# Moving the row-maxima DMAs from the sync engine's queue to the scalar engine's queue, and reordering the waits of the query stacking

A Trainium2 kernel in raw Bass, reviewed for correctness before it was run.

## The reference

~~~python
import numpy as np
import jax
import jax.numpy as jnp
def _softmax(x, axis=-1):
    return jax.nn.softmax(x, axis=axis)
def _gelu(x):
    return jax.nn.gelu(x, approximate=True)
def _silu(x):
    return jax.nn.silu(x)
def _sigmoid(x):
    return jax.nn.sigmoid(x)
def _layernorm(x, axis=-1, eps=1e-05):
    m = jnp.mean(x, axis=axis, keepdims=True)
    v = jnp.var(x, axis=axis, keepdims=True)
    return (x - m) / jnp.sqrt(v + eps)
def _scatter_add(tgt, idx, src, axis=0):
    return tgt.at[idx].add(src)
def _segment_sum(src, seg, n):
    return jax.ops.segment_sum(src, seg, n)
kernel_name = 'mk_seq_postln_d1_jaxref_r8_047b36'
def setup_inputs(seed: int=0):
    np.random.seed(seed)
    _w = jnp.asarray
    def _L0_attn_setup():
        import jax, jax.numpy as jnp
        import numpy as np
        B, T, C = (4, 256, 128)
        NH = 16
        HS = C // NH
        key = jax.random.key(seed)
        k1, k2, k3, k4, k5 = jax.random.split(key, 5)
        s_in = 1.0 / np.sqrt(C)
        x = jax.random.normal(k1, (B, T, C), dtype=jnp.float32)
        w_attn = jax.random.normal(k2, (C, 3 * C), dtype=jnp.float32) * s_in
        b_attn = jnp.zeros((3 * C,), dtype=jnp.float32)
        w_proj = jax.random.normal(k3, (C, C), dtype=jnp.float32) * s_in
        b_proj = jnp.zeros((C,), dtype=jnp.float32)
        return {'x': x, 'w_attn': w_attn, 'b_attn': b_attn, 'w_proj': w_proj, 'b_proj': b_proj}
    _L0_attn_in = _L0_attn_setup()
    def _L0_ffn_setup():
        import jax, jax.numpy as jnp
        import numpy as np
        DIM = 128
        def _reference_tuple_inner(x, W_r, W_k, W_v, mu_r, mu_k):
            B, T, C = x.shape
            x_prev = jnp.concatenate([jnp.zeros((B, 1, C), x.dtype), x[:, :-1, :]], axis=1)
            xr = mu_r * x + (1.0 - mu_r) * x_prev
            xk = mu_k * x + (1.0 - mu_k) * x_prev
            r = jax.nn.sigmoid(jnp.einsum('btc,dc->btd', xr, W_r))
            k = jnp.einsum('btc,dc->btd', xk, W_k)
            k_act = jnp.square(jax.nn.relu(k))
            out = r * jnp.einsum('btc,dc->btd', k_act, W_v)
            new_state = x[:, -1, :]
            return (out, new_state)
        key = jax.random.key(seed)
        ks = jax.random.split(key, 6)
        B, T, C = (8, 256, DIM)
        x = jax.random.normal(ks[0], (B, T, C), dtype=jnp.float32)
        s = 1.0 / np.sqrt(C)
        W_r = jax.random.uniform(ks[1], (C, C), jnp.float32, -s, s)
        W_k = jax.random.uniform(ks[2], (C, C), jnp.float32, -s, s)
        W_v = jax.random.uniform(ks[3], (C, C), jnp.float32, -s, s)
        mu_r = jax.random.uniform(ks[4], (C,), jnp.float32)
        mu_k = jax.random.uniform(ks[5], (C,), jnp.float32)
        return {'x': x, 'W_r': W_r, 'W_k': W_k, 'W_v': W_v, 'mu_r': mu_r, 'mu_k': mu_k}
    _L0_ffn_in = _L0_ffn_setup()
    _d = {'L0_attn_x': _L0_attn_in['x'], 'L0_attn_w_attn': _L0_attn_in['w_attn'], 'L0_attn_b_attn': _L0_attn_in['b_attn'], 'L0_attn_w_proj': _L0_attn_in['w_proj'], 'L0_attn_b_proj': _L0_attn_in['b_proj'], 'L0_ffn_W_r': _L0_ffn_in['W_r'], 'L0_ffn_W_k': _L0_ffn_in['W_k'], 'L0_ffn_W_v': _L0_ffn_in['W_v'], 'L0_ffn_mu_r': _L0_ffn_in['mu_r'], 'L0_ffn_mu_k': _L0_ffn_in['mu_k']}
    _x0 = _d['L0_attn_x']
    _d['L0_attn_x'] = jax.random.normal(jax.random.fold_in(jax.random.key(seed), 1), (8, 512, 128), dtype=_x0.dtype)
    del _x0
    return _d
def reference(L0_attn_x, L0_attn_w_attn, L0_attn_b_attn, L0_attn_w_proj, L0_attn_b_proj, L0_ffn_W_r, L0_ffn_W_k, L0_ffn_W_v, L0_ffn_mu_r, L0_ffn_mu_k):
    def _L0_attn_ref(x, w_attn, b_attn, w_proj, b_proj):
        import jax, jax.numpy as jnp
        import numpy as np
        B, T, C = (4, 256, 128)
        NH = 16
        HS = C // NH
        Bsz, Tlen, Cdim = x.shape
        qkv = x @ w_attn + b_attn
        q, k, v = jnp.split(qkv, 3, axis=2)
        def heads(t):
            return t.reshape(Bsz, Tlen, NH, HS).transpose(0, 2, 1, 3)
        q, k, v = (heads(q), heads(k), heads(v))
        scale = 1.0 / np.sqrt(HS).astype(np.float32)
        att = jnp.einsum('bhqd,bhkd->bhqk', q, k) * scale
        causal = jnp.tril(jnp.ones((Tlen, Tlen), dtype=bool))
        att = jnp.where(causal, att, -jnp.inf)
        att = jax.nn.softmax(att, axis=-1)
        y = jnp.einsum('bhqk,bhkd->bhqd', att, v)
        y = y.transpose(0, 2, 1, 3).reshape(Bsz, Tlen, Cdim)
        return y @ w_proj + b_proj
    def _L0_ffn_ref(x, W_r, W_k, W_v, mu_r, mu_k):
        import jax, jax.numpy as jnp
        import numpy as np
        DIM = 128
        def _reference_tuple_inner(x, W_r, W_k, W_v, mu_r, mu_k):
            B, T, C = x.shape
            x_prev = jnp.concatenate([jnp.zeros((B, 1, C), x.dtype), x[:, :-1, :]], axis=1)
            xr = mu_r * x + (1.0 - mu_r) * x_prev
            xk = mu_k * x + (1.0 - mu_k) * x_prev
            r = jax.nn.sigmoid(jnp.einsum('btc,dc->btd', xr, W_r))
            k = jnp.einsum('btc,dc->btd', xk, W_k)
            k_act = jnp.square(jax.nn.relu(k))
            out = r * jnp.einsum('btc,dc->btd', k_act, W_v)
            new_state = x[:, -1, :]
            return (out, new_state)
        return _reference_tuple_inner(x, W_r, W_k, W_v, mu_r, mu_k)[0]
    x = L0_attn_x
    x = _layernorm(x + _L0_attn_ref(x, L0_attn_w_attn, L0_attn_b_attn, L0_attn_w_proj, L0_attn_b_proj), axis=-1)
    x = _layernorm(x + _L0_ffn_ref(x, L0_ffn_W_r, L0_ffn_W_k, L0_ffn_W_v, L0_ffn_mu_r, L0_ffn_mu_k), axis=-1)
    return x
_drawn_inputs = setup_inputs
def setup_inputs(seed=0):
    import zlib
    import numpy as np
    out = dict(_drawn_inputs(seed))
    spreads = {'L0_attn_b_attn': (0.0, 0.1), 'L0_attn_b_proj': (0.0, 0.1)}
    factors = {'L0_ffn_W_r': 3.02, 'L0_ffn_mu_r': 6.064}
    for name, (base, spread) in spreads.items():
        noise = np.random.default_rng([zlib.crc32(name.encode()), seed]).standard_normal(out[name].shape)
        drawn = base * np.exp(spread * noise) if base else spread * noise
        out[name] = jnp.asarray(drawn.astype(out[name].dtype))
    for name, factor in factors.items():
        out[name] = (out[name] * factor).astype(out[name].dtype)
    return out
~~~

## The kernel before

This version passed the check below.

Parts that the change does not touch are left out, as marked.

~~~python
from contextlib import ExitStack
import concourse.bass as bass
from concourse import mybir
F32 = mybir.dt.float32
BF16 = mybir.dt.bfloat16
U32 = mybir.dt.uint32
ALU = mybir.AluOpType
ACT = mybir.ActivationFunctionType
P = 128
NB, T, C = 8, 512, 128
NH = 16
HD = C // NH
NT = T // P
HG = 4
SLOTS = NH // HG
SCALE = float(HD) ** -0.5
EPS = 1e-5
LOWEST = -3.4e38
MASKED = -1e30
Q_PARTS = (0, 0, 0, 1, 1, 2)
K_PARTS = (0, 1, 2, 0, 1, 0)
MAX_ROW = len(Q_PARTS) * HD
PAIRS = SLOTS // 2
VW = 32
PCOL = (0, 512, 1024, 896)
PW = 1280
EX_PAIR = ([(0, 1), (0, 3)], [(1, 0)], [(0, 0)], [(0, 2), (1, 2)], [(1, 1), (1, 3)])
MX_PAIR = ([(0, 2)], [(0, 3)], [(1, 3)], [(0, 0), (1, 0)], [(1, 2)], [(0, 1), (1, 1)])
EX_FILLS = [[(2 * p + h, t) for h, t in fill] for p in range(HG // 2) for fill in EX_PAIR]
MX_FILLS = [[(2 * p + h, t) for h, t in fill] for p in range(HG // 2) for fill in MX_PAIR]
EX_UNITS, MX_UNITS = len(EX_FILLS), len(MX_FILLS)
STEPS = MX_UNITS
NO_EX = (7, 8)
EX_AT = {step: u for u, step in enumerate(s for s in range(STEPS) if s not in NO_EX)}
PV_AT = {1: 0, 3: 1, 7: 2, 9: 3}
PE_AT = {"maxT0": 2, "xT": 4, "q": 7, "k": 10, "Y1": 12, "maxT1": 16, "ynT": 17, "proj": 20, "v": 23, "maxT2": 26,
         "x1T": 30, "Y0": 35, "kT": 38, "maxT3": 41, "r": 42, "kv": 44}
ACT_AT = {"maxT0": 2, "xT": 4, "q": 6, "sums1": 9, "k": 11, "q_mid": 12, "k_mid": 15, "maxT1": 16, "ynT": 16, "norm2":
          20, "norm2b": 23, "v": 25, "maxT2": 26, "share0": 31, "share1": 32, "sums0": 33, "share2": 36, "share3": 37,
          "kT": 38, "maxT3": 40, "r": 41}
DVE_AT = {"aggregates2": 0, "q": 10, "Y1": 11, "k": 12, "add1": 20, "stats1": 22, "stats1b": 22, "aggregates1": 23,
          "norm1b": 26, "norm1": 27, "Y0": 35, "gated": 44, "add2": 46, "stats2": 47, "stats2b": 47}
POOL_AT = {"deviations2": 0, "residual": 1, "q_low": 2, "k_low": 3, "deviations1": 6, "mix1": 7, "mix0": 9, "squares":
           9}
MX_BANKS = 3
EX_BANKS = 2
def head_of(g, h):
    return h * SLOTS + g
SHARED_ORDER = sorted(PE_AT, key=PE_AT.get)
HEAD_ORDER = "xT q k v wT bp maxT3".split()
TAIL_ORDER = ["Y1"]
SHARED_BANK = dict.fromkeys("maxT0 xT q Y1 maxT1 proj v maxT2 Y0 kT maxT3 kv wT".split(), 0) | \
    dict.fromkeys("k ynT x1T r bp".split(), 1)
def shared_uses():
# ... lines 55 to 58 left out
    for b in range(NB):
        for name in SHARED_ORDER:
            prev_missing = b == 0 and name in ("Y1", "ynT", "proj", "x1T", "kT", "r", "kv")
            next_missing = b == NB - 1 and name in ("xT", "q", "k", "v", "maxT3")
            if not (prev_missing or next_missing):
                n[SHARED_BANK[name]] += 1
# ... lines 65 to 69 left out
SHARED_USES = shared_uses()
LOOP_FROM, LOOP_TO = 2, 6
def shared_use(name, b):
    if isinstance(b, int):
        return SHARED_USES[b, name]
    first = SHARED_USES[LOOP_FROM, name]
    per = SHARED_USES[LOOP_FROM + 1, name] - first
    return (b - LOOP_FROM) * per + first
def wait(eng, sem, value):
    if not isinstance(value, int) or value > 0:
# ... lines 80 to 84 left out
def block_kernel(nc, x, w_attn, b_attn, w_proj, b_proj, W_r, W_k, W_v, mu_r, mu_k, out):
    with ExitStack() as ctx:
        def sb(name, shape, dt=F32):
            return ctx.enter_context(nc.sbuf_tensor(name, shape, dt))
        def sem(name):
            return ctx.enter_context(nc.semaphore(name))
# ... lines 91 to 112 left out
        xT = sb("xT", [P, T])
        q_part = sb("q_part", [P, 3, T], BF16)
        k_part = sb("k_part", [P, 3, T], BF16)
        q_rest = sb("q_rest", [P, T])
        k_rest = sb("k_rest", [P, T])
        q_st = [sb(f"q_st{i}", [P, NH, T], BF16) for i in range(2)]
        k_st = [sb(f"k_st{i}", [P, NH, T], BF16) for i in range(2)]
        vals = [sb(f"vals{i}", [P, NT, NH, VW]) for i in range(2)]
        yn = sb("yn", [P, NT, C])
# ... lines 122 to 141 left out
        m_part = sb("m_part", [P, NT, 2, HG], BF16)
        m_rows = sb("m_rows", [2 * HG, T], BF16)
        probs = [sb(f"probs{i}", [P, HG, PW]) for i in range(2)]
        yT = sb("yT", [P, T])
        rden = sb("rden", [P, NT, HG, 2])
        def bank_of(name):
            return ctx.enter_context(nc.psum_tensor(name, [P, T], F32))
# ... lines 149 to 159 left out
        ones_stacked = [sem(f"ones_stacked{i}") for i in range(2)]
        q_stacked, k_stacked = sem("q_stacked"), sem("k_stacked")
        rows_stacked = sem("rows_stacked")
        mx_full, mx_read = sem("mx_full"), sem("mx_read")
        ex_full, exp_done = sem("ex_full"), sem("exp_done")
# ... lines 165 to 168 left out
        sh_read = [sem(f"sh_read{i}") for i in range(2)]
        high = [sem("q_high"), sem("k_high")]
        mid = [sem("q_mid"), sem("k_mid")]
        low = [sem("q_low"), sem("k_low")]
        xres_ready = sem("xres_ready")
        bn = [sem("bn1"), sem("bn2")]
# ... lines 175 to 185 left out
        relu_half = sem("relu_half")
        kact_half, r_half, gate_half = sem("kact_half"), sem("r_half"), sem("gate_half")
        kv_half, gated_half, h2_half = sem("kv_half"), sem("gated_half"), sem("h2_half")
        passed_v, passed_g, passed_s = sem("passed_v"), sem("passed_g"), sem("passed_s")
        x_d = x.rearrange("b (t p) c -> b p t c", p=P)
        out_d = out.rearrange("b (t p) c -> b p t c", p=P)
        Q_DMAS = 16 * (len(Q_PARTS) + 1)
        K_DMAS = 16 * len(K_PARTS)
        def fixed(b):
            return isinstance(b, int)
        def has_prev(b):
            return not fixed(b) or b >= 1
        def has_next(b):
            return not fixed(b) or b <= NB - 2
        def exists(b, g):
            return not fixed(b) or 0 <= SLOTS * b + g < NB * SLOTS
        def over_sequences(eng, body):
            for b in range(LOOP_FROM):
                body(b, b % 2)
            with eng.Fori(LOOP_FROM // 2, LOOP_TO // 2) as i:
                for par in range(2):
                    body(i * 2 + par, par)
            for b in range(LOOP_TO, NB):
                body(b, b % 2)
        def ex_bank(b, g, u):
            deep = fixed(b) and b == NB - 1 and g >= SLOTS - 2
            banks = ex_ps + mx_ps if deep else ex_ps
            before = EX_BANKS if deep and g == SLOTS - 2 and u < EX_BANKS else len(banks)
            return banks[u % len(banks)], before
        def wait_full(eng, name, b):
            i = SHARED_BANK[name]
            wait(eng, sh_full[i], shared_use(name, b))
            return sh_ps[i], sh_read[i]
        def wait_read(eng, name, b):
            wait(eng, sh_read[SHARED_BANK[name]], shared_use(name, b))
        ynT_ps = x1T_ps = kv_ps = [mx_ps[0], ex_ps[0]]
        proj_ps = kT_ps = [mx_ps[1], ex_ps[1]]
        r_ps = [mx_ps[2], pv_ps]
        HALF = T // 2
        half_tiles = lambda half: range(half * NT // 2, (half + 1) * NT // 2)
        half_cols = lambda half: slice(half * HALF, (half + 1) * HALF)
        in_bank = lambda t: slice(t * P % HALF, t * P % HALF + P)
        block = ctx.enter_context(nc.Block())
        @block.sync
        def _(sp):
            def stack(which, part, b, par):
                if part == 0:
                    wait_apart(sp, exp_done, (b - 1) * (SLOTS * EX_UNITS), passed_s)
                if which == 0 and part == 0:
                    sp.dma_start(q_st[par][MAX_ROW:MAX_ROW + 2, :, :], zero_b[:, :]).then_inc(q_stacked, 16)
                st, part_of, sem_of = ((q_st[par], q_part, q_stacked), (k_st[par], k_part, k_stacked))[which]
                wait(sp, (high, mid, low)[part][which], b + 1)
                for band, band_part in enumerate((Q_PARTS, K_PARTS)[which]):
                    if band_part == part:
                        sp.dma_start(st[band * HD:(band + 1) * HD, :, :], part_of[:, part, :]).then_inc(sem_of, 16)
            def stack_maxima(b, par, g, step_b, name):
                wait_read(sp, name, step_b)
                first = head_of(g, 0)
                sp.dma_start(q_st[par][MAX_ROW:MAX_ROW + 2, first::SLOTS, :],
                             m_rows[:, :]).then_inc(rows_stacked, 16)
            def store(b):
                wait(sp, o_done, b * NT + NT)
                sp.dma_start(out_d[b], o_sb[:, :, :]).then_inc(stored, 16)
            sp.dma_start(x_in[0][:, :, :], x_d[0]).then_inc(xin_loaded[0], 16)
            sp.dma_start(w_in[:, :], w_attn).then_inc(w_in_loaded, 16)
            sp.dma_start(b_q[:, :], b_attn[0:C].rearrange("(h d a) -> d h a", d=HD, a=1),
                         allow_slow_non_contiguous=True).then_inc(b_qk_loaded, 16)
            sp.dma_start(b_k[:, :], b_attn[C:2 * C].rearrange("(h d a) -> d h a", d=HD, a=1),
                         allow_slow_non_contiguous=True).then_inc(b_qk_loaded, 16)
            for w, wd in enumerate((W_r, W_k, W_v)):
                sp.dma_start(w_ffn[:, w, :], wd).then_inc(w_loaded, 16)
            sp.dma_start(w_o[:, :], w_proj).then_inc(w_loaded, 16)
            sp.dma_start(b_v[:, :], b_attn[2 * C:3 * C].rearrange("(p a) -> p a", a=1)).then_inc(vecs_loaded, 16)
            sp.dma_start(b_o[:, :], b_proj.partition_broadcast(P)).then_inc(vecs_loaded, 16)
            for i, m in enumerate((mu_r, mu_k)):
                sp.dma_start(mu[i][:, :], m.rearrange("(p a) -> p a", a=1)).then_inc(vecs_loaded, 16)
            sp.wait_ge(consts_g, 5)
            sp.dma_start(k_st[0][MAX_ROW:MAX_ROW + 2, :, :], neg_one[:, :]).then_inc(ones_stacked[0], 16)
            sp.wait_ge(consts_v, 4)
            for part in range(3):
                for which in range(2):
                    stack(which, part, 0, 0)
            sp.dma_start(x_in[1][:, :, :], x_d[1]).then_inc(xin_loaded[1], 16)
            sp.wait_ge(consts_g, 11)
            sp.dma_start(k_st[1][MAX_ROW:MAX_ROW + 2, :, :], neg_one[:, :]).then_inc(ones_stacked[1], 16)
            sp.wait_ge(consts_v, 8)
            stack_maxima(0, 0, 0, -1, "maxT3")
            def body(b, par):
                for g in range(SLOTS):
                    if g == 0:
                        if not fixed(b) or b >= 2:
                            wait_read(sp, "proj", b - 1)
                        sp.dma_start(x_res[par][:, :, :], x_d[b]).then_inc(xres_loaded[par], 16)
                    if exists(b, g + 1):
                        if g < SLOTS - 1:
                            stack_maxima(b, par, g + 1, b, f"maxT{g}")
                        else:
                            stack_maxima(b + 1, 1 - par, 0, b, f"maxT{g}")
                    if g == 0 and has_next(b):
                        for part in range(2):
                            for which in range(2):
                                stack(which, part, b + 1, 1 - par)
                    elif g == 1 and has_next(b):
                        for which in range(2):
                            stack(which, 2, b + 1, 1 - par)
                    if g == 2 and (not fixed(b) or b >= 2):
                        store(b - 2)
                    if g == 3 and (not fixed(b) or b + 2 < NB):
                        wait_read(sp, "xT", b - 1)
                        sp.dma_start(x_in[par][:, :, :], x_d[b + 2]).then_inc(xin_loaded[par], 16)
            over_sequences(sp, body)
            store(NB - 2)
            for half in range(2):
                tiles = half_tiles(half)
                sp.wait_ge(o_done, (NB - 1) * NT + tiles.stop)
                sp.dma_start(out_d[NB - 1][:, tiles.start:tiles.stop, :], o_sb[:, tiles.start:tiles.stop, :]
                             ).then_inc(stored, 16)
            sp.wait_ge(stored, 16 * (NB + 1))
        @block.tensor
        def _(pe):
            mm = pe.matmul
            def bank(name, b):
                i = SHARED_BANK[name]
                wait(pe, sh_read[i], shared_use(name, b) - 1)
                return sh_ps[i], sh_full[i]
            def transpose4(name, b, src):
                ps, full = bank(name, b)
                for t in range(NT):
                    last = pe.transpose(ps[:, t * P:(t + 1) * P], src(t), ident[:, :])
                last.then_inc(full, 1)
            def product4(name, b, lhs, rhs):
                ps, full = bank(name, b)
                for t in range(NT):
                    last = mm(ps[:, t * P:(t + 1) * P], lhs[:, t * P:(t + 1) * P], rhs, start=True, stop=True)
                last.then_inc(full, 1)
            def product(name, b, lhs, rhs):
                ps, full = bank(name, b)
                mm(ps[:, :], lhs, rhs, start=True, stop=True).then_inc(full, 1)
            def x_transposed(step_b, b, par):
                wait(pe, xin_loaded[par], (b // 2 + 1) * 16 if fixed(b) else (b - par) * 8 + 16)
                transpose4("xT", step_b, lambda t: x_in[par][:, t, :])
            def queries(step_b):
                wait_read(pe, "xT", step_b)
                product("q", step_b, w_q[:, :], xT[:, :])
            def keys(step_b):
                product("k", step_b, w_k[:, :], xT[:, :])
            def values(step_b):
                product4("v", step_b, xT, w_in[:, 2 * C:3 * C])
            def maxima(b, par, g, u):
                if g == 0 and u == 0:
                    wait(pe, q_stacked, b * Q_DMAS + Q_DMAS)
                    wait(pe, k_stacked, b * K_DMAS + K_DMAS)
                wait(pe, mx_read, b * (SLOTS * MX_UNITS) + (g * MX_UNITS + u - MX_BANKS + 1))
                ps, at = mx_ps[u % MX_BANKS], 0
                for h, t in MX_FILLS[u]:
                    n, hd = (t + 1) * P, head_of(g, h)
                    last = mm(ps[:, at:at + n], q_st[par][:, hd, t * P:(t + 1) * P], k_st[par][:, hd, 0:n],
                              start=True, stop=True)
                    at += n
                last.then_inc(mx_full, 1)
            def logits(b, par, g, u):
                if u == 0:
                    wait(pe, rows_stacked, b * (SLOTS * 16) + (g * 16 + 16))
                (ps, before), at = ex_bank(b, g, u), 0
                wait(pe, exp_done, b * (SLOTS * EX_UNITS) + (g * EX_UNITS + u - before + 1))
                if ps in mx_ps:
                    wait(pe, mx_read, NB * SLOTS * MX_UNITS)
                for h, t in EX_FILLS[u]:
                    n, hd = T - t * P, head_of(g, h)
                    last = mm(ps[:, at:at + n], k_st[par][:, hd, t * P:(t + 1) * P], q_st[par][:, hd, t * P:T],
                              start=True, stop=True)
                    at += n
# ... lines 358 to 365 left out
            def weighted_values(b, par, g, t):
                wait(pe, causal, b * (SLOTS * 2 * NT) + (g * 2 * NT + NT + t + 1))
                if t == 0 and g % 2 == 0:
                    wait(pe, yT_done, b * PAIRS + g // 2)
                if t == 0 and g == 0:
                    wait_read(pe, "v", b - 1)
                for h in range(HG):
                    last = mm(pv_ps[h * VW:(h + 1) * VW, t * P:T], vals[par][:, t, head_of(g, h), :],
                              probs[g % 2][:, h, PCOL[t]:PCOL[t] + T - t * P],
                              start=(t == 0 and g % 2 == 0), stop=(t == NT - 1 and g % 2 == 1),
                              skip_group_check=True)
                if t == NT - 1:
# ... lines 378 to 417 left out
            for u in range(MX_UNITS):
                maxima(0, 0, 1, u)
                if u == 3:
                    max_transposed("maxT3", -1, 0, 0)
            pe.wait_ge(ones_stacked[1], 16)
            def body(b, par):
                for g in range(SLOTS):
                    for step in range(STEPS):
                        if step in EX_AT:
                            logits(b, par, g, EX_AT[step])
                        if exists(b, g + 2):
                            if g < 2:
                                maxima(b, par, g + 2, step)
                            else:
                                maxima(b + 1, 1 - par, g - 2, step)
                        if step in PV_AT and exists(b, g - 1):
                            if g:
                                weighted_values(b, par, g - 1, PV_AT[step])
                            else:
                                weighted_values(b - 1, 1 - par, SLOTS - 1, PV_AT[step])
                        at = g * STEPS + step
                        if at == PE_AT[f"maxT{g}"] and exists(b, g + 1):
                            max_transposed(f"maxT{g}", b, b, g + 1)
                        if at == PE_AT["Y0"]:
                            back_to_rows("Y0", b, b, 0)
# ... lines 443 to 474 left out
                    last = pe.transpose(ynT_ps[half][:, in_bank(t)], yn[:, t, :], ident[:, :])
                last.then_inc(ynT_half, 1)
            for half in range(2):
                pe.wait_ge(ynT_copied, half + 1)
                for t in half_tiles(half):
                    last = mm(proj_ps[half][:, in_bank(t)], ynT[:, t * P:(t + 1) * P], w_o[:, :], start=True, stop=True)
                last.then_inc(proj_half, 1)
            for half in range(2):
                pe.wait_ge(x1_done, last_b * NT + half_tiles(half).stop)
                for t in half_tiles(half):
                    last = pe.transpose(x1T_ps[half][:, in_bank(t)], x1[:, t, :], ident[:, :])
                last.then_inc(x1T_half, 1)
            for half in range(2):
                cols = half_cols(half)
                pe.wait_ge(mixed_half, 2 * half + 1)
                mm(kT_ps[half][:, 0:HALF], w_ffnT[:, 1, :], mixT[1][:, cols], start=True, stop=True
                   ).then_inc(kT_half, 1)
                pe.wait_ge(mixed_half, 2 * half + 2)
                for t in half_tiles(half):
                    last = mm(r_ps[half][:, in_bank(t)], mixT[0][:, t * P:(t + 1) * P], w_ffnT[:, 0, :],
                              start=True, stop=True)
                last.then_inc(r_half, 1)
            for half in range(2):
                pe.wait_ge(kact_half, half + 1)
                for t in half_tiles(half):
                    last = mm(kv_ps[half][:, in_bank(t)], kact[:, t * P:(t + 1) * P], w_ffnT[:, 2, :],
                              start=True, stop=True)
                last.then_inc(kv_half, 1)
        @block.scalar
        def _(act):
            def copy(name, b, dst, cols=T):
                ps, read = wait_full(act, name, b)
                act.activation(dst, ps[0:dst.shape[0], 0:cols], ACT.Copy).then_inc(read, 1)
            def exps(b, g, u):
                if u == 0:
                    wait(act, pv_done, b * SLOTS + (g - 1))
                wait(act, ex_full, b * (SLOTS * EX_UNITS) + (g * EX_UNITS + u + 1))
                src = ex_bank(b, g, u)[0][:, :]
                (h, t), *more = EX_FILLS[u]
                if (h + 1, t) in more:
                    src = src.rearrange("p (h q) -> p h q", h=2)
                    dst = probs[g % 2][:, h:h + 2, PCOL[t]:PCOL[t] + T - t * P]
                else:
                    dst = probs[g % 2][:, h, PCOL[t]:PCOL[t] + T]
                act.activation(dst, src, ACT.Exp, scale=SCALE).then_inc(exp_done, 1)
            def max_rows(name, step_b, n):
                wait(act, rows_stacked, n * 16)
                copy(name, step_b, m_rows[:, :])
            def sums(b, j):
                wait(act, pv_done, b * SLOTS + (2 * j + 2))
                if j == 1:
                    wait_full(act, "Y0", b)
                elif has_prev(b):
                    wait_full(act, "Y1", b)
                act.activation(yT[:, :], pv_ps[:, :], ACT.Copy).then_inc(yT_done, 1)
            q_and_k = (("q", q_part, q_rest, b_q), ("k", k_part, k_rest, b_k))
            def highs(i, step_b, b):
                name, part, _, bias = q_and_k[i]
                wait(act, (q_stacked, k_stacked)[i], b * (Q_DMAS, K_DMAS)[i])
                ps, _ = wait_full(act, name, step_b)
                act.activation(part[:, 0, :], ps[:, :], ACT.Identity, bias=bias[:, 0:1]).then_inc(high[i], 1)
            def mids(i, step_b, b):
                name, part, rest, _ = q_and_k[i]
                wait_read(act, name, step_b)
                act.activation(part[:, 1, :], rest[:, :], ACT.Copy).then_inc(mid[i], 1)
            def values(step_b, b, par):
                wait(act, pv_done, b * SLOTS - SLOTS)
                ps, read = wait_full(act, "v", step_b)
                dst = vals[par][:, :, :, :].rearrange("p t (i s) w -> p (t i) s w", s=2)
                src = ps[:, :].rearrange("p (i s d) -> p i s d", s=2, d=HD)
                for s in range(2):
                    last = act.activation(dst[:, :, s, s * HD:(s + 1) * HD], src[:, :, s, :], ACT.Copy)
                last.then_inc(read, 1)
            def share(i, step_b, b):
                wait(act, mixed, b * 2)
                ps, read = wait_full(act, "x1T", step_b)
                m = 1 - i // 2
                if i % 2 == 0:
                    act.activation(mix_cur[m][:, :], ps[:, :], ACT.Copy, scale=mu[m][:, 0:1])
                else:
                    act.activation(mix_prev[m][:, 1:T], ps[:, 0:T - 1], ACT.Copy, scale=mu_rest[m][:, 0:1]
                                   ).then_inc(key_shares if i == 1 else read, 1)
            def ffn_normed(b, tiles):
                wait(act, stored, b * 16)
                wait(act, shift_ready, b + 1)
                for t in tiles:
                    act.activation(o_sb[:, t, :], h2[:, t, :], ACT.Identity, scale=rstd[1][:, t:t + 1],
                                   bias=shift[:, t:t + 1]).then_inc(o_done, 1)
            def rectify(step_b):
                ps, read = wait_full(act, "kT", step_b)
                act.activation(relu[:, :], ps[:, :], ACT.Relu).then_inc(read, 1)
            def gates(step_b):
                ps, read = wait_full(act, "r", step_b)
                act.activation(gate[:, :, :], ps[:, :].rearrange("p (t c) -> p t c", t=NT), ACT.Tanh, scale=0.5
                               ).then_inc(read, 1)
            copy("xT", -1, xT[:, :])
            act.wait_ge(b_qk_loaded, 32)
            highs(0, -1, 0)
            highs(1, -1, 0)
            mids(0, -1, 0)
            mids(1, -1, 0)
            act.wait_ge(consts_g, 10)
            values(-1, 0, 0)
            copy("wT", -1, w_ffnT[:, :, :].rearrange("p w c -> p (w c)"), 3 * C)
            max_rows("maxT3", -1, 0)
            act.wait_ge(consts_g, 14)
            act.wait_ge(consts_v, 7)
            def body(b, par):
                for g in range(SLOTS):
                    for step in range(STEPS):
                        if step in EX_AT:
                            exps(b, g, EX_AT[step])
                        at = g * STEPS + step
                        if at == ACT_AT[f"maxT{g}"] and exists(b, g + 1):
                            max_rows(f"maxT{g}", b, b * SLOTS + (g + 1))
                        if not fixed(b) or b >= 2:
                            if at == ACT_AT["norm2"]:
                                ffn_normed(b - 2, (0, 1))
                            if at == ACT_AT["norm2b"]:
                                ffn_normed(b - 2, (2, 3))
                        if at == ACT_AT["sums0"]:
                            sums(b, 0)
                        if at == ACT_AT["sums1"] and has_prev(b):
                            sums(b - 1, 1)
                        if has_next(b):
                            if at == ACT_AT["xT"]:
                                copy("xT", b, xT[:, :])
                            for i, name in enumerate(("q", "k")):
                                if at == ACT_AT[name]:
                                    highs(i, b, b + 1)
                                if at == ACT_AT[f"{name}_mid"]:
                                    mids(i, b, b + 1)
                            if at == ACT_AT["v"]:
                                values(b, b + 1, 1 - par)
                        if has_prev(b):
                            if at == ACT_AT["ynT"]:
                                copy("ynT", b, ynT[:, :])
                            for i in range(4):
                                if at == ACT_AT[f"share{i}"]:
                                    share(i, b, b - 1)
                            if at == ACT_AT["kT"]:
                                rectify(b)
                            if at == ACT_AT["r"]:
                                gates(b)
            over_sequences(act, body)
            last_b = NB - 1
            sums(last_b, 1)
            ffn_normed(last_b - 1, range(NT))
            for half in range(2):
                cols = half_cols(half)
                act.wait_ge(ynT_half, half + 1)
                act.activation(ynT[:, cols], ynT_ps[half][:, 0:HALF], ACT.Copy).then_inc(ynT_copied, 1)
            for half in range(2):
                first, n = (1, HALF) if half == 0 else (HALF + 1, HALF - 1)
                act.wait_ge(x1T_half, half + 1)
                for i in (1, 0):
                    act.activation(mix_prev[i][:, first:first + n], x1T_ps[half][:, 0:n], ACT.Copy,
                                   scale=mu_rest[i][:, 0:1]).then_inc(prev_half, 1)
            for half in range(2):
                tiles, cols = half_tiles(half), half_cols(half)
                act.wait_ge(kT_half, half + 1)
                act.activation(relu[:, cols], kT_ps[half][:, 0:HALF], ACT.Relu).then_inc(relu_half, 1)
                act.wait_ge(r_half, half + 1)
                act.activation(gate[:, tiles.start:tiles.stop, :],
# ... lines 639 to 641 left out
        def _(dve):
# ... lines 643 to 661 left out
            def rests(i, step_b, b):
                name, part, rest, bias = (("q", q_part, q_rest, b_q), ("k", k_part, k_rest, b_k))[i]
                wait(dve, high[i], b + 1)
                wait(dve, low[i], b)
                ps, read = wait_full(dve, name, step_b)
                dve.scalar_tensor_tensor(out=rest[:, :], in0=ps[:, :], scalar=bias[:, 0:1], in1=part[:, 0, :],
                                         op0=ALU.add, op1=ALU.subtract).then_inc(read, 1)
            def normalise(name, step_b, b, j):
# ... lines 670 to 673 left out
                wait(dve, rden_done, b * PAIRS + (j + 1))
                if j == 0 and has_prev(b):
                    wait_full(dve, "ynT", step_b)
                dst = yn[:, :, :].rearrange("p t (h g d) -> p (t h) g d", h=HG, d=HD)[:, :, 2 * j:2 * j + 2, :]
# ... lines 678 to 720 left out
            def ffn_aggregates(b):
                aggregates(1, b)
            dve.memset(q_st[0][:, 0:NH // 2, :].bitcast(U32), 0).then_inc(consts_v, 1)
            dve.wait_ge(w_in_loaded, 16)
            for i, w in enumerate((w_q, w_k)):
                dve.tensor_copy(w[:, :].rearrange("p (d h) -> p d h", d=HD),
                                w_in[:, i * C:(i + 1) * C].rearrange("p (h d) -> p d h", d=HD)).then_inc(consts_v, 1)
            dve.memset(q_st[0][:, NH // 2:NH, :].bitcast(U32), 0).then_inc(consts_v, 1)
            dve.wait_ge(vecs_loaded, 64)
            dve.tensor_copy(b_v_wide[:, :], b_v[:, 0:1].to_broadcast([P, P])).then_inc(consts_v, 1)
# ... lines 731 to 734 left out
            rests(1, -1, 0)
            for i, (part, rest) in enumerate(((q_part, q_rest), (k_part, k_rest))):
                dve.wait_ge(mid[i], 1)
                dve.tensor_tensor(part[:, 2, :], rest[:, :], part[:, 1, :], ALU.subtract).then_inc(low[i], 1)
            dve.memset(q_st[1][:, :, :].bitcast(U32), 0).then_inc(consts_v, 1)
            ps, read = wait_full(dve, "bp", -1)
            dve.tensor_tensor(b_out[:, :], ps[:, 0:C], b_o[:, :], ALU.add).then_inc(read, 1)
            dve.wait_ge(mask_ready, 2)
            for g in range(2):
                for u in range(MX_UNITS):
                    reduce_maxima(0, g, u)
                max_parts(0, g, "maxT3" if g else None, -1)
            def body(b, par):
                for g in range(SLOTS):
                    for step in range(STEPS):
                        if exists(b, g + 2):
                            if g < 2:
                                reduce_maxima(b, g + 2, step)
                            else:
                                reduce_maxima(b + 1, g - 2, step)
                        at = g * STEPS + step
# ... lines 756 to 764 left out
                        if has_prev(b):
# ... lines 766 to 785 left out
                            if at == DVE_AT["stats2b"]:
                                ffn_statistics(b - 1, (2, 3))
                    if exists(b, g + 2):
                        if g < 2:
                            max_parts(b, g + 2, f"maxT{g}", b)
                        else:
                            max_parts(b + 1, g - 2, f"maxT{g}", b)
            over_sequences(dve, body)
            last_b = NB - 1
# ... lines 795 to 800 left out
            for half in range(2):
                part = slice(half * NT * HG // 2, (half + 1) * NT * HG // 2)
                dst = yn[:, :, :].rearrange("p t (h g d) -> p (t h) g d", h=HG, d=HD)[:, part, SLOTS - 2:SLOTS, :]
                dve.tensor_tensor(dst, y[:, part, 0:2 * HD].rearrange("p i (s d) -> p i s d", s=2),
                                  rec[:, part, :].unsqueeze(3).to_broadcast([P, NT * HG // 2, 2, HD]), ALU.mult
                                  ).then_inc(yn_half, 1)
            def sum_statistics(i, half, total, total_done):
# ... lines 808 to 856 left out
        def _(pool):
# ... lines 858 to 863 left out
            def lows(i, b):
                part, rest = ((q_part, q_rest), (k_part, k_rest))[i]
                wait(pool, mid[i], b + 1)
                pool.tensor_tensor(part[:, 2, :], rest[:, :], part[:, 1, :], ALU.subtract).then_inc(low[i], 1)
            def residual_biased(b, par):
                wait(pool, xres_loaded[par], (b // 2 + 1) * 16 if fixed(b) else (b - par) * 8 + 16)
                pool.tensor_tensor(x_res[par][:, :, :], x_res[par][:, :, :],
                                   b_out[:, :].unsqueeze(1).to_broadcast([P, NT, C]), ALU.add).then_inc(xres_ready, 1)
# ... lines 872 to 883 left out
            def mix(i, step_b, b):
                if i == 1:
                    wait(pool, key_shares, b + 1)
                else:
                    wait_read(pool, "x1T", step_b)
                if has_prev(b):
# ... lines 890 to 903 left out
            pool.memset(zero_b[:, :], 0.0).then_inc(consts_g, 1)
            pool.memset(k_st[0][:, :, :].bitcast(U32), 0).then_inc(consts_g, 1)
            pool.memset(ident_b[:, :], 0.0).then_inc(consts_g, 1)
            pool.wait_ge(consts_g, 6)
# ... lines 908 to 915 left out
            ones_column(0)
            pool.memset(k_st[1][:, :, :].bitcast(U32), 0).then_inc(consts_g, 1)
            pool.memset(vals[1][:, :, :, :], 0.0).then_inc(consts_g, 1)
            pool.wait_ge(consts_g, 12)
# ... lines 920 to 925 left out
            def others(b, par, at):
                if at == POOL_AT["deviations2"] and (not fixed(b) or b >= 2):
                    deviations(1, b - 2)
                if at == POOL_AT["residual"]:
# ... lines 930 to 964 left out
_INS = ["L0_attn_x", "L0_attn_w_attn", "L0_attn_b_attn", "L0_attn_w_proj", "L0_attn_b_proj",
        "L0_ffn_W_r", "L0_ffn_W_k", "L0_ffn_W_v", "L0_ffn_mu_r", "L0_ffn_mu_k"]
def kernel(**inputs):
# ... lines 968 to 973 left out
    for name in _INS:
        a = _np.ascontiguousarray(inputs[name])
        arrays[f"in_{name}_dram"] = a
        args.append(nc.dram_tensor(f"in_{name}_dram", a.shape, _mybir.dt.from_np(a.dtype), kind="ExternalInput").ap())
    shape = inputs["L0_attn_x"].shape
    args.append(nc.dram_tensor("out_0_dram", shape, _mybir.dt.float32, kind="ExternalOutput").ap())
# ... lines 980 to 983 left out
~~~

## The change

The small DMA that writes row maxima from `m_rows` into the spare rows of `q_st` is now issued by the scalar engine, one step after that engine has copied the maxima out of PSUM. The sync queue's long stacking sequences then no longer delay it, so the logits of the next head group can start sooner. In `stack`, the wait on `high`, `mid` or `low` now precedes the DMA that zeroes the spare rows. This keeps the sync queue in step with the scalar engine now that its own waits on the maxima are gone.

~~~diff
--- before.py
+++ after.py
@@ -230,20 +230,15 @@
         def _(sp):
             def stack(which, part, b, par):
                 if part == 0:
                     wait_apart(sp, exp_done, (b - 1) * (SLOTS * EX_UNITS), passed_s)
+                st, part_of, sem_of = ((q_st[par], q_part, q_stacked), (k_st[par], k_part, k_stacked))[which]
+                wait(sp, (high, mid, low)[part][which], b + 1)
                 if which == 0 and part == 0:
                     sp.dma_start(q_st[par][MAX_ROW:MAX_ROW + 2, :, :], zero_b[:, :]).then_inc(q_stacked, 16)
-                st, part_of, sem_of = ((q_st[par], q_part, q_stacked), (k_st[par], k_part, k_stacked))[which]
-                wait(sp, (high, mid, low)[part][which], b + 1)
                 for band, band_part in enumerate((Q_PARTS, K_PARTS)[which]):
                     if band_part == part:
                         sp.dma_start(st[band * HD:(band + 1) * HD, :, :], part_of[:, part, :]).then_inc(sem_of, 16)
-            def stack_maxima(b, par, g, step_b, name):
-                wait_read(sp, name, step_b)
-                first = head_of(g, 0)
-                sp.dma_start(q_st[par][MAX_ROW:MAX_ROW + 2, first::SLOTS, :],
-                             m_rows[:, :]).then_inc(rows_stacked, 16)
             def store(b):
                 wait(sp, o_done, b * NT + NT)
                 sp.dma_start(out_d[b], o_sb[:, :, :]).then_inc(stored, 16)
             sp.dma_start(x_in[0][:, :, :], x_d[0]).then_inc(xin_loaded[0], 16)
@@ -268,20 +263,14 @@
             sp.dma_start(x_in[1][:, :, :], x_d[1]).then_inc(xin_loaded[1], 16)
             sp.wait_ge(consts_g, 11)
             sp.dma_start(k_st[1][MAX_ROW:MAX_ROW + 2, :, :], neg_one[:, :]).then_inc(ones_stacked[1], 16)
             sp.wait_ge(consts_v, 8)
-            stack_maxima(0, 0, 0, -1, "maxT3")
             def body(b, par):
                 for g in range(SLOTS):
                     if g == 0:
                         if not fixed(b) or b >= 2:
                             wait_read(sp, "proj", b - 1)
                         sp.dma_start(x_res[par][:, :, :], x_d[b]).then_inc(xres_loaded[par], 16)
-                    if exists(b, g + 1):
-                        if g < SLOTS - 1:
-                            stack_maxima(b, par, g + 1, b, f"maxT{g}")
-                        else:
-                            stack_maxima(b + 1, 1 - par, 0, b, f"maxT{g}")
                     if g == 0 and has_next(b):
                         for part in range(2):
                             for which in range(2):
                                 stack(which, part, b + 1, 1 - par)
@@ -519,8 +508,13 @@
                 act.activation(dst, src, ACT.Exp, scale=SCALE).then_inc(exp_done, 1)
             def max_rows(name, step_b, n):
                 wait(act, rows_stacked, n * 16)
                 copy(name, step_b, m_rows[:, :])
+            def stack_maxima(b, par, g, step_b, name):
+                wait_read(act, name, step_b)
+                first = head_of(g, 0)
+                act.dma_start(q_st[par][MAX_ROW:MAX_ROW + 2, first::SLOTS, :],
+                              m_rows[:, :]).then_inc(rows_stacked, 16)
             def sums(b, j):
                 wait(act, pv_done, b * SLOTS + (2 * j + 2))
                 if j == 1:
                     wait_full(act, "Y0", b)
@@ -576,8 +570,9 @@
             act.wait_ge(consts_g, 10)
             values(-1, 0, 0)
             copy("wT", -1, w_ffnT[:, :, :].rearrange("p w c -> p (w c)"), 3 * C)
             max_rows("maxT3", -1, 0)
+            stack_maxima(0, 0, 0, -1, "maxT3")
             act.wait_ge(consts_g, 14)
             act.wait_ge(consts_v, 7)
             def body(b, par):
                 for g in range(SLOTS):
@@ -586,8 +581,13 @@
                             exps(b, g, EX_AT[step])
                         at = g * STEPS + step
                         if at == ACT_AT[f"maxT{g}"] and exists(b, g + 1):
                             max_rows(f"maxT{g}", b, b * SLOTS + (g + 1))
+                        if at == ACT_AT[f"maxT{g}"] + 1 and exists(b, g + 1):
+                            if g < SLOTS - 1:
+                                stack_maxima(b, par, g + 1, b, f"maxT{g}")
+                            else:
+                                stack_maxima(b + 1, 1 - par, 0, b, f"maxT{g}")
                         if not fixed(b) or b >= 2:
                             if at == ACT_AT["norm2"]:
                                 ffn_normed(b - 2, (0, 1))
                             if at == ACT_AT["norm2b"]:
~~~

## The check

The check is the build for the chip, then a run in the instruction-level simulator with its race detector on. The run must end, and the outputs must be finite and agree with the reference within bounds. The ways it can end:

A. it passes
B. a data race: two accesses to the same memory (SBUF, PSUM or DRAM) that nothing orders, a PSUM bank conflict among them
C. a semaphore race: a wait that different increments can meet, or an increment or clear that is not ordered with a wait and can change what the wait sees
D. deadlock or hang: instructions wait on each other for ever, whether the build finds the cycle, the simulator stops, or the run times out
E. NaN or inf turns up in an output or on the way
F. wrong values: finite, but they differ from the reference by more than the check allows
G. a read of memory that was never written or still holds another tile's data, or an access out of bounds
H. the build refuses the kernel: no space, an operand or instruction that the hardware rules do not allow, or a check of the builder such as low-precision accumulation
I. the chip stops the program with an error

## The review, before the run

**Counts on `rows_stacked`.** All increments now come from ACT: one in the prologue, then one per existing group `g + 1`. Before `max_rows(f"maxT{g}", b, b * SLOTS + (g + 1))`, ACT has issued 1 + 4b + g DMAs, exactly the `n` it waits for. PE waits `b * (SLOTS * 16) + (g * 16 + 16)`. For (b+1, 0) that is 64(b+1) + 16, and the DMA in group 3 of body b is number 4b + 5, which gives the same value. Each DMA lands before `max_rows` permits the next, so two DMAs never mix on this semaphore.

**Placement.** `STEPS` is 12. The trigger steps `ACT_AT + 1` are 3, 17, 27 and 41, each inside its own group (0–11, 12–23, 24–35, 36–47). Every DMA is issued once, and `exists(b, g + 1)` guards copy and DMA alike.

**`m_rows`.** ACT writes it. The DMA reads it after `wait_read(act, name, step_b)`, which needs the copy's completion increment. The next overwrite waits on `rows_stacked`. Safe both ways.

**Deadlock.** The new ACT wait is on a copy ACT issued a step earlier. PE uses the shared bank serially, so the count is reached as soon as that copy finishes. Logits of group g+1 need the rows only at its step 0, after ACT has issued them. Moving `wait(sp, high...)` ahead of the zero DMA makes no cycle: `highs` for b waits `q_stacked` at `b * Q_DMAS`, which counts only earlier sequences.

**Spare rows of `q_st`, now written from two queues.** Zero before maxima: the zero DMA counts in `q_stacked`, PE waits the full 112(b+1) in `maxima`, then DVE reduces, PE transposes, and ACT copies and issues. Maxima before the next zero: `wait_apart(sp, exp_done, ...)` needs every exponential of the sequence that last used the buffer. Those follow logits that waited on `rows_stacked`. PE may read other groups meanwhile, but `first::SLOTS` selects disjoint heads.

**Ordering SP lost (least trusted place).** The old prologue call made SP wait until PE had consumed sequence 0's stack. Without it, in body 0 `wait_apart` has value 0. A zero DMA placed there could add 16 to `q_stacked` while the first seven DMAs are in flight, so a wait for 112 could pass early. The reorder closes this. The zero DMA for sequence 1 now follows `high[0] >= 2`, and the `highs` behind that increment waited on `q_stacked >= 112` and on PE's "q" product, which comes after PE's prologue wait. For `k_stacked` the wait on `high[1]` already preceded the DMA.

**Other SP transfers.**
- `x_res[par]` waits on the "proj" read from b = 2. Bodies 0 and 1 are first uses.
- `x_in[par]` waits on the "xT" read of step b-1, which orders the PE transposes.
- `store` waits on `o_done`, and ACT waits on `stored` before rewriting `o_sb`.
- `q_st[1]` and `k_st[1]` still sit behind `consts_v` 8 and `consts_g` 11.

**First DMA on ACT.** It targets `q_st[0]`, whose memset reaches it through `consts_v` 4, the stack, PE and DVE. Dropping `consts_v` 8 from its path costs nothing.

**Build.** The Trainium skill's DMA page puts both SP and ACT on the hardware descriptor path for plain copies. Shapes and dtypes are unchanged. In the loop, the new wait uses the same `shared_use` value that `wait_full` already uses on ACT.

**Numerics.** The same bytes reach the same rows before the same matmuls.

The body of `wait_apart` is not shown. However, the sequence it now forms, followed by a wait on `high` and then a DMA, already existed for the key stack.

Chances: A 0.89, B 0.04, C 0.03, D 0.02, E 0.002, F 0.005, G 0.003, H 0.01, I 0.

Forecast: A

## The result

The version passed the check. It also gave the right result on a Trainium2 chip.

## An earlier try

An earlier version of this change failed with a semaphore race:

~~~text
SemaphoreRace: SP (I-91) increments semaphore 113:q_stacked from 112 to 128 and is not ordered after PE (I-328)'s wait for it >= 112, which can be met by SP (I-67) (incremented it to 16), SP (I-69) (incremented it to 32), SP (I-70) (incremented it to 48), SP (I-71) (incremented it to 64), SP (I-77) (incremented it to 80), SP (I-78) (incremented it to 96), SP (I-83) (incremented it to 112) and also by SP (I-69) (incremented it to 32), SP (I-70) (incremented it to 48), SP (I-71) (incremented it to 64), SP (I-77) (incremented it to 80), SP (I-78) (incremented it to 96), SP (I-83) (incremented it to 112) and this update: on hardware the wait may pass after either.
~~~

From that version to this one:

~~~diff
--- before.py
+++ after.py
@@ -225,22 +225,22 @@
         half_tiles = lambda half: range(half * NT // 2, (half + 1) * NT // 2)
         half_cols = lambda half: slice(half * HALF, (half + 1) * HALF)
         in_bank = lambda t: slice(t * P % HALF, t * P % HALF + P)
         block = ctx.enter_context(nc.Block())
         @block.sync
         def _(sp):
             def stack(which, part, b, par):
                 if part == 0:
                     wait_apart(sp, exp_done, (b - 1) * (SLOTS * EX_UNITS), passed_s)
+                st, part_of, sem_of = ((q_st[par], q_part, q_stacked), (k_st[par], k_part, k_stacked))[which]
+                wait(sp, (high, mid, low)[part][which], b + 1)
                 if which == 0 and part == 0:
                     sp.dma_start(q_st[par][MAX_ROW:MAX_ROW + 2, :, :], zero_b[:, :]).then_inc(q_stacked, 16)
-                st, part_of, sem_of = ((q_st[par], q_part, q_stacked), (k_st[par], k_part, k_stacked))[which]
-                wait(sp, (high, mid, low)[part][which], b + 1)
                 for band, band_part in enumerate((Q_PARTS, K_PARTS)[which]):
                     if band_part == part:
                         sp.dma_start(st[band * HD:(band + 1) * HD, :, :], part_of[:, part, :]).then_inc(sem_of, 16)
             def store(b):
                 wait(sp, o_done, b * NT + NT)
                 sp.dma_start(out_d[b], o_sb[:, :, :]).then_inc(stored, 16)
             sp.dma_start(x_in[0][:, :, :], x_d[0]).then_inc(xin_loaded[0], 16)
             sp.dma_start(w_in[:, :], w_attn).then_inc(w_in_loaded, 16)
             sp.dma_start(b_q[:, :], b_attn[0:C].rearrange("(h d a) -> d h a", d=HD, a=1),
~~~

## Which parts matter

Each of these was run through the same check:

- the change without its part at lines 234 to 237 (from `if which == 0 and part == 0:`) of the kernel before: failed with a semaphore race ("SemaphoreRace: SP (I-91) increments semaphore 113:q_stacked from 112 to 128 and is not ordered after PE (I-328)'s wait for it >= 112, which can be met by SP (I-67) (incremented it to 16), SP (I-69) (incremented it to 32), SP (I-70) (incremented it to 48), SP (I-71) (incremented it to 64), SP (I-77) (incremented it to 80), SP (I-78) (incremented it to 96), SP (I-83) (incremented it to 112) and also by SP (I-69) (incremented it to 32), SP (I-70) (incremented it to 48), SP (I-71) (incremented it to 64), SP (I-77) (incremented it to 80), SP (I-78) (increment")
- the change without its part at lines 241 to 245 (from `def stack_maxima(b, par, g, step_b, name):`) of the kernel before: passed the check

## Why

The change moves a DMA to another queue. What it needs is every order that the code relied on and the old position on SP gave, including orders that no line there spelled out.

**`q_stacked` (the place that decided it).** Each sequence adds seven increments of 16: one zero DMA and six bands, so `Q_DMAS` is 112. PE's `wait(pe, q_stacked, b * Q_DMAS + Q_DMAS)` for sequence 0 is a wait for 112. It is sound only if nothing of sequence 1 can add to the count before all seven DMAs of sequence 0 have landed.

In the kernel before, SP's prologue call `stack_maxima(0, 0, 0, -1, "maxT3")` gave that order. Its `wait_read` needed ACT's copy of a PE transpose, and PE made that transpose after its wait for 112. The call for "maxT0" in body 0, which also stood ahead of sequence 1's zero DMA, gave it again. Both are gone from SP.

What remained in `stack` ahead of sequence 1's zero DMA was `wait_apart(sp, exp_done, (b - 1) * (SLOTS * EX_UNITS), passed_s)`. For b = 1 its value is 0. For b + 1 with b ≥ 1 it asks for 40b exponentials. Those follow logits of the previous sequence's last group, and PE issues these after the wait in question, so only the first trip was open.

The moved wait closes it. `wait(sp, (high, mid, low)[part][which], b + 1)` now stands before the zero DMA, so SP needs `high[0]` at 2. ACT gives that second increment in `highs(0, 0, 1)`, which itself waits for `q_stacked` at 112. It also comes after ACT's prologue copy of "maxT3" and PE's "q" product of body 0, and both follow PE's wait.

**The runs decide this.** The earlier try equals the change without the moved wait, and it failed: the increment "from 112 to 128" is not ordered after PE's wait for 112. The second set in the message leaves out I-67, the first zero DMA, and takes the new update in its place: 6 × 16 + 16 = 112. PE could then have read the spare rows before that zero DMA had landed. In `q_st[0]` DVE's memset had already put zeros there, so the set named in the message would not by itself give a wrong value.

**`k_stacked`.** It has no zero DMA. Its first band of sequence 1 already stood behind the wait on `high[1]`, whose increment follows `k_stacked` at 96.

**`rows_stacked` and `m_rows`.** ACT copies, waits for that copy with `wait_read(act, name, step_b)`, and issues the DMA. The next overwrite waits in `max_rows` for `n * 16`, with n = 4b + g + 1, the number of DMAs issued so far. One DMA is in flight at a time, so PE's wait for 64b + 16g + 16 has one meaning. Dropping the `wait_read` would let the DMA read `m_rows` before the copy had landed (not run).

**Spare rows of `q_st`.** Maxima follow zeros through PE's wait, the DVE reduction, the PE transpose and ACT's copy. The next zeros follow the exponentials of the buffer's last user. Slices `first::SLOTS` of different groups share no head.

**Issue steps.** `ACT_AT + 1` gives 3, 17, 27 and 41, each inside its own group of 12. A copy at a group's last step would put its DMA in the next group, where the test uses another `g`. The DMA would never be issued and PE would wait for ever (not run).

**Not settled.** Leaving out the part at lines 241 to 245 only keeps an unused function, so its pass says little. The removed SP calls and the new ACT calls were not run apart. The body of `wait_apart` is not shown. No timing is shown, so any gain in speed is open.

## On a chip

The kernel also gave the right result on a Trainium2 chip, but one right run does not by itself prove the orders. The Trainium skill's page "DMA: Bandwidth & Descriptors" says that a DMA's engines finish independently and that queues do not order DMAs, so safety rests on the semaphore waits traced in the code.

## The review in hindsight

The forecast was right, and the step that decided it was this one: "Without it, in body 0 `wait_apart` has value 0. A zero DMA placed there could add 16 to `q_stacked` while the first seven DMAs are in flight, so a wait for 112 could pass early." That is the race the earlier try reported, with the same numbers. The review asked what order the deleted prologue call had given as a side effect. It then showed that the moved wait restores that order through `highs` and PE's "q" product.

There are two small flaws. "The old prologue call made SP wait until PE had consumed sequence 0's stack" says too much. The call showed only that PE had passed its wait and finished the maxima ahead of that transpose, which is all the argument needs.

The review also treats the gap at body 0 without saying why later sequences were covered in the old order. The count of 40b on `exp_done` covers them, and that would have shown the fault belongs to the first trip alone.

## What to carry to other kernels

When a DMA and its wait move from one queue to another, list what the old queue's later instructions gained from that wait, since they lose it. Check the first trip in particular, where a wait whose value scales with the trip number may be 0 and order nothing. For a semaphore that counts several DMAs, ask whether an increment of the next round can stand in for a missing one of this round. The Trainium skill's DMA page gives the hardware reason: two DMAs in flight on one semaphore can fill each other's count.
